# A change to a kernel

A Trainium2 kernel in Tile for eight cores. Each change is traced through the code before it is run; then its result is given, and at the end why.

## The inputs

From the reference program:

~~~python
kernel_name = 'mk_xattn_ffn_d1_seqx_r4_750c02'
~~~

The reference program's inputs, by name, type and shape, before any split over the cores:

~~~text
x: bfloat16 [16, 128, 512]
ctx_2048: bfloat16 [16, 128, 512]
L0_xattn_w_in: bfloat16 [384, 128]
L0_xattn_b_in: bfloat16 [384]
L0_xattn_w_out: bfloat16 [128, 128]
L0_xattn_b_out: bfloat16 [128]
L0_xattn_w_ct: bfloat16 [128, 128]
L0_xattn_b_ct: bfloat16 [128]
L0_ffn_Wr: bfloat16 [16, 512]
L0_ffn_bias: bfloat16 [16]
L0_ffn_Wg: bfloat16 [16, 512, 256]
L0_ffn_Wu: bfloat16 [16, 512, 256]
L0_ffn_Wd: bfloat16 [16, 256, 512]
L0_ffn_sWg: bfloat16 [512, 256]
L0_ffn_sWu: bfloat16 [512, 256]
L0_ffn_sWd: bfloat16 [256, 512]
~~~

## The kernel

This version passes the check below.

~~~python
from contextlib import ExitStack
import numpy as np
import ml_dtypes
import concourse.bass as bass
from concourse import mybir
import concourse.replica_groups as rg
BF = mybir.dt.bfloat16
F32 = mybir.dt.float32
FP16 = mybir.dt.float16
U32 = mybir.dt.uint32
I32 = mybir.dt.int32
AF = mybir.ActivationFunctionType
ALU = mybir.AluOpType
AX = mybir.AxisListType
ET = mybir.EngineType
SH = ("core_a", "core_b", "hbm")
NE = 16
CAP = 56
XW = 256 + CAP
HEADS = ((0, 0), (0, 1), (1, 0), (1, 1), (0, 2), (0, 3), (1, 2), (1, 3))
def input_shard_spec():
    return {"x": (SH, None, None), "ctx_2048": (SH, None, None)}
def _consts():
    c = np.zeros((128, 416), np.float32)
    c[:, 0:128] = np.eye(128)
    p = np.arange(128) % 64
    k = np.arange(64)
    c[:, 128:192] = k[None, :] >= p[:, None]
    c[:, 192:256] = k[None, :] <= p[:, None]
    c[:, 256:272] = np.arange(16)[None, :]
    c[:, 272:400] = np.triu(np.ones((128, 128)), 1)
    for n, (_, i) in enumerate(HEADS):
        c[32 * i:32 * i + 32, 400 + n] = 1
    return c.astype(ml_dtypes.bfloat16)
def _band():
    p, k = np.arange(128)[:, None], np.arange(256)[None, :]
    m = (k >= p) & (k <= p + 128)
    m = np.stack([m & (k >= 64), m, m & (k < 192)], axis=1)
    return np.where(m, 0.0, -1e30).astype(ml_dtypes.bfloat16)
def kernel(tc, ins, outs):
    nc = tc.nc
    out = outs[0]
    x_d, ctx_d = ins["x"], ins["ctx_2048"]
    PS = bass.MemoryType.PSUM
    with (
        tc.tile_pool(name="sb", bufs=1) as sb,
        tc.tile_pool(name="wk", bufs=2) as wk,
        tc.tile_pool(name="ps", bufs=1, space=PS) as ps,
        ExitStack() as stack,
    ):
        pool_a = tc.tile_pool(name="pa", bufs=1, space=PS)
        pa = pool_a.__enter__()
        def big():
            return pa.tile([128, 2, 512], F32, name="big", tag="big", bufs=2)
        def one_bank():
            return PB[0].tile([128, 512], F32, name="ob", tag="ob", bufs=4)
        def acc():
            return ps.tile([128, 2, 512], F32, name="acc", tag="acc", bufs=1)
        def gen(shape=(128, 512), dt=F32):
            return ps.tile(list(shape), dt, name="gen", tag="gen", bufs=2)
        x = [sb.tile([128, 512], BF, name=f"x{b}") for b in range(2)]
        wqp = sb.tile([128, 2, 2, 128], BF, name="wqp")
        rows = sb.tile([1, 384], BF, name="rows")
        w_in = ins["L0_xattn_w_in"]
        with tc.manual_schedule(engines={ET.SP, ET.Activation, ET.DVE}):
            nc.sync.dma_start(out=x[0][:], in_=x_d[0])
            nc.scalar.dma_start(out=rows[:], in_=ins["L0_xattn_b_in"].rearrange("(o n) -> o n", o=1))
            nc.vector.memset(wqp[:], 0.0)
            for i in range(4):
                (nc.scalar if i % 2 else nc.sync).dma_start(out=wqp[32 * i:32 * i + 16], in_=w_in[0:256, :].rearrange("(j a i d) e -> i d j a e", j=2, a=2, i=4)[i])
            nc.scalar.preload_act_table_set("exp_and_others")
        cst = sb.tile([128, 416], BF, name="cst")
        cd = nc.inline_tensor(_consts(), name="cst_blob")
        nc.sync.dma_start(out=cst[:], in_=cd[:, :])
        win = sb.tile([128, 128], BF, name="win")
        nc.sync.dma_start(out=win[:], in_=w_in[256:384, :])
        nc.sync.dma_start(out=x[1][:], in_=x_d[1])
        rbo, rbc, rfb = (sb.tile([1, l], BF, name=n) for n, l in (("rbo", 128), ("rbc", 128), ("rfb", 16)))
        for t, n in ((rbo, "L0_xattn_b_out"), (rbc, "L0_xattn_b_ct"), (rfb, "L0_ffn_bias")):
            nc.sync.dma_start(out=t[:], in_=ins[n].rearrange("(o n) -> o n", o=1))
        wout = sb.tile([128, 128], BF, name="wout")
        nc.sync.dma_start(out=wout[:], in_=ins["L0_xattn_w_out"][:, :])
        wct = sb.tile([128, 128], BF, name="wct")
        nc.sync.dma_start(out=wct[:], in_=ins["L0_xattn_w_ct"][:, :])
        wr = sb.tile([16, 512], BF, name="wr")
        nc.sync.dma_start(out=wr[:], in_=ins["L0_ffn_Wr"][:, :])
        iota = sb.tile([128, 256], FP16, name="iota")
        nc.sync.dma_start(out=iota[:], in_=nc.inline_tensor(np.tile(np.arange(256, dtype=np.float16), (128, 1)), name="iota_blob")[:, :])
        ctx = sb.tile([128, 2, 512], BF, name="ctx")
        nc.sync.dma_start(out=ctx[:], in_=ctx_d.rearrange("b e t -> e b t"))
        wg = [sb.tile([128, 4, 256], BF, name=f"wg{s}") for s in range(NE + 1)]
        wu = [sb.tile([128, 4, 256], BF, name=f"wu{s}") for s in range(NE + 1)]
        wd = [sb.tile([128, 2, 512], BF, name=f"wd{s}") for s in range(NE + 1)]
        for s in range(NE + 1):
            g_d = ins["L0_ffn_sWg"][:, :] if s == 0 else ins["L0_ffn_Wg"][s - 1]
            u_d = ins["L0_ffn_sWu"][:, :] if s == 0 else ins["L0_ffn_Wu"][s - 1]
            d_d = ins["L0_ffn_sWd"][:, :] if s == 0 else ins["L0_ffn_Wd"][s - 1]
            nc.sync.dma_start(out=wg[s][:], in_=g_d.rearrange("(c p) i -> p c i", p=128))
            nc.sync.dma_start(out=wu[s][:], in_=u_d.rearrange("(c p) i -> p c i", p=128))
            nc.sync.dma_start(out=wd[s][:], in_=d_d.rearrange("(c p) h -> p c h", p=128))
        ident = cst[:, 0:128]
        tri = cst[:, 128:256].rearrange("p (a c) -> p a c", a=2)
        iota16 = cst[:, 256:272]
        pre_m = cst[:, 272:400]
        hmask = cst[:, 400:408]
        hot = sb.tile([128, 128], BF, name="hot")
        nc.vector.memset(hot[:], 0.0)
        ones = sb.tile([128, 512], BF, name="ones")
        nc.vector.memset(ones[:], 1.0)
        nhalf = sb.tile([128, 1], F32, name="nhalf")
        nc.vector.memset(nhalf[:], -0.5)
        rpad = sb.tile([1, 8, 32], BF, name="rpad")
        nc.vector.memset(rpad[:], 0.0)
        one = ones[0:1, 0:1]
        xp = [sb.tile([128, 640], BF, name=f"xn{b}") for b in range(2)]
        xn = [t[:, 64:576] for t in xp]
        qqt = [[sb.tile([128, 1280], BF, name=f"qq{b}{k}", tag=f"qq{b}{k}") for k in range(4)] for b in range(2)]
        qq = [[t[:].rearrange("p (h c) -> p h c", h=2) for t in r] for r in qqt]
        vt = [sb.tile([128, 8, 4, 34], BF, name=f"v{b}") for b in range(2)]
        wop = sb.tile([128, 4, 2, 16], BF, name="wop")
        bvp = sb.tile([1, 128], BF, name="bvp")
        for b in range(2):
            for o in (0, 576):
                nc.gpsimd.memset(xp[b][:, o:o + 64], 0.0)
        def prep_qq(b):
            for k in range(4):
                for o in (0, 576):
                    nc.gpsimd.memset(qq[b][k][:, :, o:o + 64], 0.0)
        def prep_vt(b):
            nc.gpsimd.memset(vt[b][:], 0.0)
            for a in range(2):
                nc.gpsimd.memset(vt[b][64 * a:64 * a + 64, :, :, 17 * a + 16:17 * a + 17], 1.0)
        wM = [sb.tile([128, 4, 128], BF, name=f"wM{p}") for p in range(2)]
        bqz = sb.tile([128, 8], BF, name="bqz")
        wv = sb.tile([128, 128], BF, name="wv")
        woT = sb.tile([128, 128], BF, name="woT")
        cols = sb.tile([128, 8], F32, name="cols")
        colc = sb.tile([128, 2], F32, name="colc")
        bvb = sb.tile([128, 1], BF, name="bvb")
        colo = sb.tile([128, 1], F32, name="colo")
        wrT = sb.tile([128, 4, 16], BF, name="wrT")
        x1 = [sb.tile([128, 512], F32, name=f"x1{b}") for b in range(2)]
        xn2 = [sb.tile([128, 512], BF, name=f"xn2{b}") for b in range(2)]
        xT = [sb.tile([128, 4, 128], BF, name=f"xT{b}") for b in range(2)]
        Mh = [sb.tile([128, 16], BF, name=f"Mh{b}") for b in range(2)]
        Gh = [sb.tile([128, 16], BF, name=f"Gh{b}") for b in range(2)]
        Ak = [sb.tile([128, 256], BF, name=f"Ak{b}") for b in range(2)]
        Ss = [sb.tile([128, 256], BF, name=f"Ss{b}") for b in range(2)]
        dg = [sb.tile([128, 2, 128], BF, name=f"dg{b}") for b in range(2)]
        SwT = [sb.tile([128, 2, 128], BF, name=f"SwT{b}") for b in range(2)]
        orow = [sb.tile([1, 2, 16], I32, name=f"orow{b}") for b in range(2)]
        fl = sb.tile([1, 2, 18], F32, name="fl")
        recs = sb.tile([128, 2, 2, 2, 8, 1], F32, name="recs")
        bad = sb.tile([1, 1], I32, name="bad")
        res = [sb.tile([128, 512], BF, name=f"res{b}") for b in range(2)]
        every = sb.tile([128, 8, 2, 512], BF, name="every")
        wt = acc()
        OV, FO, PB = {}, {}, []
        def warm(n):
            for _ in range(n):
                nc.tensor.matmul(wt[:, 0], lhsT=hot[:], rhs=ones[:], start=True, stop=True)
        def heat(b):
            nc.tensor.matmul(OV[b][:, 0, 272:512], lhsT=hot[:], rhs=ones[:, 0:240], start=False, stop=False, skip_group_check=True)
        pb = {}
        def prep_m():
            for p in range(2):
                mp = pb["m", p] = big()
                for z in range(2):
                    i = 2 * p + z
                    r = slice(32 * i, 32 * i + 16)
                    for a in range(2):
                        nc.tensor.matmul(mp[:, z, a * 128:a * 128 + 128], lhsT=wqp[r, 0, a, :], rhs=wqp[r, 1, a, :], start=True, stop=True, tile_position=(32 * i, 0))
        def prep_mc(p):
            dst = wM[p][:].rearrange("p (a z) e -> p z a e", a=2)
            src = pb["m", p][:, :, 0:256].rearrange("p z (a e) -> p z a e", a=2)
            nc.scalar.copy(dst, src) if p else nc.vector.tensor_copy(dst, src)
        def prep_c(k):
            if k == 0:
                pb[0] = gen((128, 128), BF)
                nc.tensor.transpose(pb[0][:], wop[:].rearrange("o i a d -> o (i a d)"), ident)
            elif k == 1:
                nc.scalar.copy(woT[:], pb[0][:])
            elif k == 2:
                cp = pb[1] = gen((128, 2))
                nc.tensor.matmul(cp[:, 0:1], lhsT=bvp[:], rhs=one, start=True, stop=True)
                nc.tensor.matmul(cp[:, 1:2], lhsT=rbc[:], rhs=one, start=True, stop=True)
            elif k == 3:
                nc.scalar.copy(bvb[:], pb[1][:, 0:1])
                nc.scalar.copy(colc[:], pb[1][:])
            elif k == 4:
                cp2 = pb[2] = gen((128, 1))
                nc.tensor.matmul(cp2[:], lhsT=woT[:], rhs=bvb[:], start=True, stop=False)
                nc.tensor.matmul(cp2[:], lhsT=rbo[:], rhs=one, start=False, stop=True)
            elif k == 5:
                nc.scalar.copy(colo[:], pb[2][:])
            elif k == 6:
                tpr = pb[3] = gen((128, 4, 16), BF)
                for c in range(4):
                    nc.tensor.transpose(tpr[:, c], wr[:, c * 128:(c + 1) * 128], ident[0:16, 0:16])
            else:
                nc.scalar.copy(wrT[:], pb[3][:])
        def ln_stats(src):
            st = wk.tile([128, 6], F32, name="st", tag="st")
            nc.vector.bn_stats(st[:], src)
            return st
        def ln_rs(st):
            mv = wk.tile([128, 2], F32, name="mv", tag="mv")
            nc.vector.bn_aggr(mv[:], st[:])
            ve = wk.tile([128, 1], F32, name="ve", tag="ve")
            nc.vector.tensor_scalar(ve[:], mv[:, 1:2], 1e-5, None, op0=ALU.add)
            rs = wk.tile([128, 1], F32, name="rs", tag="rs")
            nc.gpsimd.tensor_tensor(rs[:], ve[:], nhalf[:], op=ALU.pow)
            return mv, rs
        def ln_apply(src, dst, mr):
            nc.vector.tensor_scalar(dst, src, mr[0][:, 0:1], mr[1][:], op0=ALU.subtract, op1=ALU.mult)
        def qq_mm(b, n, p_=None):
            p_ = gen()[:] if p_ is None else p_
            nc.tensor.matmul(p_, lhsT=wM[n // 4][:, n % 4], rhs=xn[b], start=True, stop=True)
            return p_
        def qq_cp(b, n, p_, eng):
            dst, bias = qq[b][n // 2][:, n % 2, 64:576], cols[:, n:n + 1]
            if eng == "A":
                nc.scalar.activation(dst, p_, AF.Identity, bias=bias)
            else:
                nc.vector.tensor_scalar(dst, p_, bias, None, op0=ALU.add)
        def v_mm(b, g):
            pv = gen()
            if g == 0:
                for j in range(4):
                    nc.tensor.matmul(pv[:, j * 128:j * 128 + 128], lhsT=xp[b][:, 64 + j * 128:192 + j * 128], rhs=wv[:], start=True, stop=True)
            else:
                for j in range(5):
                    c0, c1 = (64 if j == 0 else 0), (64 if j == 4 else 128)
                    nc.tensor.matmul(pv[:, j * 128 - 64 + c0:j * 128 - 64 + c1], lhsT=xp[b][:, j * 128:128 + j * 128], rhs=wv[:, c0:c1], start=True, stop=True)
            return pv
        def v_cp(b, g, pv):
            pvv = pv[:].rearrange("p (j a h d) -> p j a h d", j=4, a=2, h=4)
            for a in range(2):
                k = a if g == 0 else 1 - a
                (nc.scalar.copy if a and b == 0 else nc.vector.tensor_copy)(vt[b][64 * a:64 * a + 64, k::2, :, 17 * a:17 * a + 16], pvv[64 * a:64 * a + 64, :, k])
        es, scs = {}, {}
        def S(u):
            b, p, j = u // 8, (u // 4) % 2, u % 4
            sc = scs[u] = big()
            for l in range(2):
                kb = 2 * j + l
                for a in range(2):
                    nc.tensor.matmul(
                        sc[64 * a:64 * a + 64, l, 0:384],
                        lhsT=xp[b][:, 64 + kb * 64:128 + kb * 64],
                        rhs=qq[b][2 * p + a][:, :, kb * 64:kb * 64 + 192],
                        start=True, stop=True, tile_position=(0, 64 * a))
        def X(u):
            e = es[u] = wk.tile([128, 4, 192], BF, name="e", tag="e", bufs=4)
            nc.scalar.activation(e[:].rearrange("p (z l) c -> p z (l c)", z=2), scs[u][:, :, 0:384], AF.Exp, scale=0.25)
        def mask(u):
            ev = es[u][:].rearrange("p l (s c) -> p l s c", s=3)[:, :, 0::2, :]
            (nc.gpsimd if u % 2 and u > 4 else nc.vector).tensor_tensor(ev, ev, tri.unsqueeze(1).to_broadcast([128, 4, 2, 64]), op=ALU.mult)
        def AV(u):
            b, p, j = u // 8, (u // 4) % 2, u % 4
            if u % 8 == 0:
                OV[b] = acc()
            ov = OV[b][:, :, 0:272].rearrange("p i (j z c) -> p i j z c", j=4, z=2)
            first = j == 0
            half, full = ((0, j - 1, 0, 64, 64), (1, j + 1, 128, 0, 64)), ((0, j, 64, 0, 128), (1, j, 0, 0, 128))
            for cs in ((full, half) if j == 0 else (half, full)):
                for z in range(2):
                    for l, q, c0, m0, m in cs:
                        if not 0 <= q < 4:
                            continue
                        nc.tensor.matmul(
                            ov[m0:m0 + m, p, q, z, :],
                            lhsT=es[u][:, 2 * l + z, c0:c0 + m],
                            rhs=vt[b][:, 2 * j + l, 2 * p + z, :],
                            start=first, stop=False,
                            tile_position=(0, m0), skip_group_check=True)
                        first = False
        def tail(b):
            t = {}
            for g in range(2):
                t["on", g] = wk.tile([128, 2, 2, 4, 16], BF, name=f"on{g}", tag=f"on{g}")
            t["st"] = wk.tile([128, 2, 6], F32, name="st2", tag="st2")
            def norm(g):
                ov = OV[b][:, :, 0:272].rearrange("p i (g c) -> p i g c", c=17)[:, :, 8 * g:8 * g + 8, :]
                rec = recs[:, b, g]
                nc.vector.reciprocal(rec, ov[:, :, :, 16:17])
                for k in range(2):
                    nc.vector.tensor_tensor(t["on", g][:, k], ov[:, :, 4 * k:4 * k + 4, 0:16], rec[:, :, 4 * k:4 * k + 4].to_broadcast([128, 2, 4, 16]), op=ALU.mult)
            def trans_mm(h0, h1):
                tp = gen((128, 512), BF)
                for k in range(2 * h0, 2 * h1):
                    nc.tensor.transpose(tp[:, k * 128:(k + 1) * 128], t["on", k // 2][:, k % 2].rearrange("p i g d -> p (i g d)"), ident)
                t["tp", h0] = tp
            def trans_cp(h0, h1, eng="A"):
                c = slice(256 * h0, 256 * h1)
                t["oT", h0] = wk.tile([128, 512], BF, name="oT", tag="oT")
                (nc.scalar.copy if eng == "A" else nc.vector.tensor_copy)(t["oT", h0][:, c], t["tp", h0][:, c])
            def wo_mm(h0, h1):
                c = slice(256 * h0, 256 * h1)
                t["po", h0] = gen()
                nc.tensor.matmul(t["po", h0][:, c], lhsT=woT[:], rhs=t["oT", h0][:, c], start=True, stop=True)
            def wo_cp(h0, h1):
                c = slice(256 * h0, 256 * h1)
                t["y", h0] = wk.tile([128, 512], BF, name="y", tag="y")
                nc.scalar.activation(t["y", h0][:, c], t["po", h0][:, c], AF.Relu, bias=colo[:])
                nc.vector.tensor_tensor(t["y", h0][:, c], t["y", h0][:, c], ctx[:, b, c], op=ALU.mult)
            def wc_mm(h0, h1):
                c = slice(256 * h0, 256 * h1)
                t["pc", h0] = gen()
                nc.tensor.matmul(t["pc", h0][:, c], lhsT=wct[:], rhs=t["y", h0][:, c], start=True, stop=True)
            def wc_cp(h0, h1):
                c = slice(256 * h0, 256 * h1)
                nc.vector.scalar_tensor_tensor(x1[b][:, c], t["pc", h0][:, c], colc[:, 1:2], x[b][:, c], op0=ALU.add, op1=ALU.add)
                for g in range(h0, h1):
                    nc.vector.bn_stats(t["st"][:, g], x1[b][:, 256 * g:256 * g + 256])
            def ln2a():
                t["mr"] = ln_rs(t["st"])
            def ln2b():
                for g in range(2):
                    ln_apply(x1[b][:, g * 256:g * 256 + 256], xn2[b][:, g * 256:g * 256 + 256], t["mr"])
            def xt_mm():
                tp = t["xt"] = gen((128, 4, 128), BF)
                for c in range(4):
                    nc.tensor.transpose(tp[:, c], xn2[b][:, c * 128:(c + 1) * 128], ident)
            def xt_cp():
                nc.vector.tensor_copy(xT[b][:], t["xt"][:])
            def lg_mm():
                pl = t["pl"] = gen((128, 16))
                for c in range(4):
                    nc.tensor.matmul(pl[:], lhsT=xT[b][:, c], rhs=wrT[:, c], start=(c == 0), stop=False)
                nc.tensor.matmul(pl[:], lhsT=ones[0:1, 0:128], rhs=rfb[:], start=False, stop=True)
            def route():
                lg = wk.tile([128, 16], F32, name="lg", tag="lg")
                m8 = wk.tile([128, 8], F32, name="m8", tag="m8")
                nm = wk.tile([128, 1], F32, name="nm", tag="nm")
                ix = wk.tile([128, 8], U32, name="ix", tag="ix")
                ixf = t["ixf"] = wk.tile([128, 2], F32, name="ixf", tag="ixf")
                oh = wk.tile([128, 16], BF, name="oh", tag="oh")
                gt = wk.tile([128, 16], BF, name="gt", tag="gt")
                ex = wk.tile([128, 16], F32, name="ex", tag="ex")
                z = t["z"] = wk.tile([128, 1], F32, name="z", tag="z")
                e2 = t["e2"] = wk.tile([128, 1], F32, name="e2", tag="e2")
                def r3():
                    nc.vector.tensor_scalar(nm[:], m8[:, 0:1], -1.0, None, op0=ALU.mult)
                    nc.scalar.activation(ex[:], lg[:], AF.Exp, bias=nm[:], accum_out=z[:])
                    nc.scalar.activation(e2[:], m8[:, 1:2], AF.Exp, bias=nm[:])
                return [
                    lambda: nc.vector.tensor_copy(lg[:], t["pl"][:]),
                    lambda: nc.vector.max(m8[:], lg[:]),
                    lambda: nc.vector.max_index(ix[:], m8[:], lg[:]),
                    lambda: nc.vector.tensor_copy(ixf[:], ix[:, 0:2]),
                    r3,
                    lambda: nc.vector.tensor_scalar(gt[:], iota16, ixf[:, 0:1], None, op0=ALU.is_gt),
                    lambda: nc.vector.tensor_scalar(oh[:], iota16, ixf[:, 0:1], None, op0=ALU.is_equal),
                    lambda: nc.vector.scalar_tensor_tensor(Gh[b][:], iota16, ixf[:, 1:2], gt[:], op0=ALU.is_gt, op1=ALU.add),
                    lambda: nc.vector.scalar_tensor_tensor(Mh[b][:], iota16, ixf[:, 1:2], oh[:], op0=ALU.is_equal, op1=ALU.add),
                ]
            def weights():
                s = wk.tile([128, 1], F32, name="s", tag="s")
                w12 = t["w12"] = wk.tile([128, 3], F32, name="w12", tag="w12")
                nc.vector.scalar_tensor_tensor(s[:], t["z"][:], 1e-9, t["e2"][:], op0=ALU.mult, op1=ALU.add)
                nc.vector.tensor_scalar(s[:], s[:], 1.0, None, op0=ALU.add)
                nc.vector.reciprocal(w12[:, 2:3], s[:])
                nc.vector.tensor_tensor(w12[:, 1:2], w12[:, 2:3], t["e2"][:], op=ALU.mult)
                nc.vector.tensor_tensor(w12[:, 0:1], w12[:, 2:3], w12[:, 1:2], op=ALU.subtract)
                nc.vector.tensor_scalar(dg[b][:, 0], ident, w12[:, 0:1], None, op0=ALU.mult)
                nc.vector.tensor_scalar(dg[b][:, 1], ident, w12[:, 1:2], None, op0=ALU.mult)
            def slots_mm():
                sp = t["sp"] = gen((128, 64))
                nc.tensor.matmul(sp[:, 0:16], lhsT=ones[:, 0:128], rhs=Gh[b][:], start=True, stop=False)
                nc.tensor.matmul(sp[:, 0:16], lhsT=pre_m, rhs=Mh[b][:], start=False, stop=True)
                nc.tensor.matmul(sp[0:1, 32:48], lhsT=ones[:, 0:1], rhs=Gh[b][:], start=True, stop=True)
                nc.tensor.matmul(sp[0:1, 48:64], lhsT=ones[:, 0:1], rhs=Mh[b][:], start=True, stop=True)
            def slots():
                sl = wk.tile([128, 2], F32, name="sl", tag="sl")
                jk = wk.tile([128, 2, 16], F32, name="jk", tag="jk")
                for k in range(2):
                    nc.vector.scalar_tensor_tensor(jk[:, k], iota16, t["ixf"][:, k:k + 1], t["sp"][:, 0:16], op0=ALU.is_equal, op1=ALU.mult, accum_out=sl[:, k:k + 1])
                nc.vector.tensor_scalar(Ak[b][:], iota[:], sl[:, 0:1], None, op0=ALU.is_equal)
                nc.vector.scalar_tensor_tensor(Ss[b][:], iota[:], sl[:, 1:2], Ak[b][:], op0=ALU.is_equal, op1=ALU.add)
                nc.vector.tensor_copy(orow[b][:], t["sp"][0:1, 32:64].rearrange("p (a c) -> p a c", a=2))
            return locals()
        def swiglu(gv, uv, n):
            th = wk.tile([128, 512], F32, name="th", tag="th", bufs=1)
            a_ = wk.tile([128, 512], F32, name="a_", tag="a_", bufs=1)
            h_ = wk.tile([128, 512], BF, name="h_", tag="h_", bufs=4)
            nc.scalar.activation(th[:, 0:n], gv, AF.Tanh, scale=0.5)
            nc.vector.scalar_tensor_tensor(a_[:, 0:n], th[:, 0:n], 1.0, gv, op0=ALU.add, op1=ALU.mult)
            nc.vector.scalar_tensor_tensor(h_[:, 0:n], a_[:, 0:n], 0.5, uv, op0=ALU.mult, op1=ALU.mult)
            return h_
        def ffn(b):
            xg = [sb.tile([128, 1280], BF, name=f"xg{b}{k}", tag=f"qq{b}{k}")[:, 0:2 * XW].rearrange("p (c t) -> p c t", c=2) for k in range(2)]
            yT = sb.tile([128, 1280], BF, name=f"yT{b}", tag=f"qq{b}2")[:, 0:4 * XW].rearrange("p (c t) -> p c t", c=4)
            for k in range(2):
                nc.gpsimd.memset(xg[k][:, :, 256:XW], 0.0)
            hs = {}
            def gather_mm():
                xb = hs["xg"] = [one_bank(), one_bank()]
                for c in range(4):
                    nc.tensor.matmul(xb[c // 2][:, c % 2 * 256:c % 2 * 256 + 256], lhsT=xn2[b][:, c * 128:(c + 1) * 128], rhs=Ss[b][:], start=True, stop=True)
            def gather_cp():
                for k in range(2):
                    (nc.scalar.copy if k else nc.vector.tensor_copy)(xg[k][:, :, 0:256], hs["xg"][k][:].rearrange("p (c t) -> p c t", c=2))
            def shared_up():
                gu = hs["gs"] = one_bank()
                for gm, (w, m) in enumerate(((wg, 0), (wg, 1), (wu, 0), (wu, 1))):
                    for c in range(4):
                        nc.tensor.matmul(gu[:, gm * 128:gm * 128 + 128], lhsT=w[0][:, c, m * 128:(m + 1) * 128], rhs=xT[b][:, c], start=(c == 0), stop=(c == 3))
            def shared_act():
                hs["sh"] = swiglu(hs["gs"][:, 0:256], hs["gs"][:, 256:512], 256)
            def shared_dn():
                if not FO:
                    FO[0] = acc()
                for m in range(2):
                    nc.tensor.matmul(FO[0][:, b], lhsT=hs["sh"][:, m * 128:m * 128 + 128], rhs=wd[0][:, m], start=(m == 0), stop=False)
            def off(eng, e):
                if e % 4 == 0:
                    _, hs[eng] = nc.values_load_multi_w_load_instructions(
                        orow[b][0:1, 0, e:e + 4], engines=[eng], min_val=0, max_val=256,
                        skip_runtime_bounds_check_because="each offset is a prefix sum of 256 one-hot entries")
                return hs[eng][e % 4]
            def up(q):
                gu = one_bank()
                for k in range(2):
                    e = 2 * q + k
                    r = off(ET.PE, e)
                    for gm, (w, m) in enumerate(((wg, 0), (wg, 1), (wu, 0), (wu, 1))):
                        o = (4 * (gm // 2) + 2 * k + m) * CAP
                        for c in range(4):
                            nc.tensor.matmul(gu[:, o:o + CAP], lhsT=w[e + 1][:, c, m * 128:(m + 1) * 128], rhs=xg[c // 2][:, c % 2, bass.ds(r, CAP)], start=(c == 0), stop=(c == 3))
                hs[q] = swiglu(gu[:, 0:4 * CAP], gu[:, 4 * CAP:8 * CAP], 4 * CAP)
            def dn(q):
                yp = gen((128, 2, 4, CAP))
                for k in range(2):
                    e = 2 * q + k
                    for c in range(4):
                        for m in range(2):
                            nc.tensor.matmul(yp[:, k, c], lhsT=wd[e + 1][:, m, c * 128:(c + 1) * 128], rhs=hs[q][:, (2 * k + m) * CAP:(2 * k + m + 1) * CAP], start=(m == 0), stop=(m == 1))
                for k in range(2):
                    r = off(ET.Activation, 2 * q + k)
                    nc.scalar.copy(yT[:, :, bass.ds(r, CAP)], yp[:, k])
            def swt_mm():
                p_ = hs["sw"] = gen((128, 2, 128))
                for c in range(2):
                    for k, S_ in ((0, Ak), (1, Ss)):
                        nc.tensor.matmul(p_[:, c], lhsT=S_[b][:, c * 128:(c + 1) * 128], rhs=dg[b][:, k], start=(k == 0), stop=(k == 1))
            def swt_cp():
                nc.vector.tensor_copy(SwT[b][:], hs["sw"][:])
            def fin_t(c):
                tp = gen((128, 512), BF)
                for k in range(4):
                    nc.tensor.transpose(tp[:, k * 128:(k + 1) * 128], yT[:, k, c * 128:(c + 1) * 128], ident)
                y_ = hs["y", c] = wk.tile([128, 512], BF, name="y_", tag="y_", bufs=2)
                nc.vector.tensor_copy(y_[:], tp[:])
            def fin_c(c):
                nc.tensor.matmul(FO[0][:, b], lhsT=SwT[b][:, c], rhs=hs["y", c][:], start=False, stop=(c == 1))
                if c:
                    nc.vector.tensor_tensor(res[b][:], FO[0][:, b], x1[b][:], op=ALU.add)
            def U(*qs):
                for q in qs:
                    up(q)
            def D(*qs):
                for q in qs:
                    dn(q)
            return locals()
        hsg = {}
        def guard():
            rv = recs[:].rearrange("p b g i h o -> p (b g i h o)")
            lo = wk.tile([128, 64], F32, name="lo", tag="lo", bufs=1)
            nok = wk.tile([128, 2], F32, name="nok", tag="nok", bufs=1)
            nokb = wk.tile([128, 1], BF, name="nokb", tag="nokb", bufs=1)
            nc.vector.tensor_scalar(lo[:], rv, 1e25, None, op0=ALU.is_le)
            nc.vector.scalar_tensor_tensor(lo[:], rv, 1e-25, lo[:], op0=ALU.is_ge, op1=ALU.mult, accum_out=nok[:, 0:1])
            nc.vector.tensor_copy(nokb[:], nok[:, 0:1])
            hsg["nok"] = nokb
        def guard_c(b):
            nc.vector.scalar_tensor_tensor(fl[:, b, 0:16], orow[b][:, 1], float(CAP), ones[0:1, 0:16], op0=ALU.is_le, op1=ALU.mult, accum_out=fl[:, b, 16:17])
        def guard_mm():
            hsg["pn"] = gen((1, 1))
            nc.tensor.matmul(hsg["pn"][:], lhsT=hsg["nok"][:], rhs=ones[:, 0:1], start=True, stop=True)
        def guard_f():
            nc.vector.tensor_tensor(fl[:, 0, 17:18], fl[:, 0, 16:17], fl[:, 1, 16:17], op=ALU.mult)
            nc.vector.scalar_tensor_tensor(fl[:, 1, 17:18], hsg["pn"][:], 8192.0, fl[:, 0, 17:18], op0=ALU.is_equal, op1=ALU.mult)
            nc.vector.tensor_scalar(bad[:], fl[:, 1, 17:18], 255.5, None, op0=ALU.is_lt)
        def slow():
            def tmp(k, dt, *shape):
                t = sb.tile([128, 1280 if dt == BF else 640], dt, name=f"tmp{k}", tag=f"qq{k}")
                v = t[:, 0:int(np.prod(shape))]
                return v.rearrange("p (a c) -> p a c", a=shape[0]) if len(shape) == 2 else v
            band = tmp("10", BF, 3, 256)
            nc.sync.dma_start(out=band, in_=nc.inline_tensor(_band(), name="band_blob")[:, :, :])
            wm = []
            for b in range(2):
                T = tail(b)
                pv = [one_bank(), one_bank()]
                vv = tmp("11", BF, 5, 128)
                for w in range(5):
                    nc.tensor.matmul(pv[w // 4][:, w % 4 * 128:w % 4 * 128 + 128], lhsT=xp[b][:, w * 128:w * 128 + 128], rhs=wv[:], start=True, stop=True)
                nc.vector.tensor_copy(vv[:, 0:4], pv[0][:].rearrange("p (w c) -> p w c", w=4))
                nc.vector.tensor_copy(vv[:, 4], pv[1][:, 0:128])
                for n, (a, i) in enumerate(HEADS):
                    qh = tmp("12", BF, 512)
                    nc.vector.tensor_scalar(qh, qq_mm(b, n), cols[:, n:n + 1], None, op0=ALU.add)
                    for j in range(4):
                        sc = gen((128, 256))
                        nc.tensor.matmul(sc[:], lhsT=qh[:, j * 128:j * 128 + 128], rhs=xp[b][:, j * 128:j * 128 + 256], start=True, stop=True)
                        sm = tmp("13", F32, 256)
                        nc.vector.tensor_tensor(sm, sc[:], band[:, (0, 1, 1, 2)[j]], op=ALU.add)
                        c4 = wk.tile([128, 4], F32, name="c4", tag="c4")
                        nc.vector.reduce_max(c4[:, 0:1], sm, axis=AX.X)
                        nc.vector.tensor_scalar(c4[:, 1:2], c4[:, 0:1], -0.25, None, op0=ALU.mult)
                        eq = tmp("00", BF, 256)
                        nc.scalar.activation(eq, sm, AF.Exp, bias=c4[:, 1:2], scale=0.25, accum_out=c4[:, 2:3])
                        nc.vector.reciprocal(c4[:, 3:4], c4[:, 2:3])
                        tp = gen((128, 2, 128), BF)
                        for w in range(2):
                            nc.tensor.transpose(tp[:, w], eq[:, w * 128:w * 128 + 128], ident)
                        eT = tmp("01", BF, 2, 128)
                        nc.scalar.copy(eT, tp[:])
                        po = gen((128, 16))
                        for w in range(2):
                            nc.tensor.matmul(po[:], lhsT=eT[:, w], rhs=vv[:, j + w, a * 64 + i * 16:a * 64 + i * 16 + 16], start=(w == 0), stop=(w == 1))
                        on = T["t"]["on", j // 2][:, j % 2].rearrange("p i g d -> p (i g d)")
                        nc.vector.tensor_scalar(on[:, i * 32 + a * 16:i * 32 + a * 16 + 16], po[:], c4[:, 3:4], None, op0=ALU.mult)
                for f in ("trans_mm", "trans_cp", "wo_mm", "wo_cp", "wc_mm", "wc_cp"):
                    T[f](0, 2)
                for f in ("ln2a", "ln2b", "xt_mm", "xt_cp", "lg_mm"):
                    T[f]()
                for f in T["route"]():
                    f()
                T["weights"]()
                m2 = wk.tile([128, 2, 16], F32, name="m2", tag="m2")
                for k, c in ((0, 2), (1, 1)):
                    nc.vector.tensor_scalar(m2[:, k], iota16, T["t"]["ixf"][:, k:k + 1], T["t"]["w12"][:, c:c + 1], op0=ALU.is_equal, op1=ALU.mult)
                nc.vector.tensor_tensor(m2[:, 0], m2[:, 0], m2[:, 1], op=ALU.add)
                wm.append(m2)
            for s in range(NE + 1):
                gu = [one_bank(), one_bank()]
                for k, w in ((0, wg), (1, wu)):
                    for m in range(2):
                        for b in range(2):
                            for c in range(4):
                                nc.tensor.matmul(gu[k][:, m * 256 + b * 128:m * 256 + b * 128 + 128], lhsT=w[s][:, c, m * 128:(m + 1) * 128], rhs=xT[b][:, c], start=(c == 0), stop=(c == 3))
                h_ = swiglu(*(g[:] for g in gu), 512)
                for b in range(2):
                    yp = gen()
                    for m in range(2):
                        nc.tensor.matmul(yp[:], lhsT=h_[:, m * 256 + b * 128:m * 256 + b * 128 + 128], rhs=wd[s][:, m], start=(m == 0), stop=(m == 1))
                    nc.vector.scalar_tensor_tensor(x1[b][:], yp[:], wm[b][:, 0, s - 1:s] if s else 1.0, x1[b][:], op0=ALU.mult, op1=ALU.add)
            for b in range(2):
                nc.gpsimd.tensor_copy(res[b][:], x1[b][:])
        with tc.manual_schedule(engines={ET.PE, ET.Activation, ET.DVE, ET.Pool}):
            warm(5)
            prep_qq(0)
            prep_qq(1)
            st0 = ln_stats(x[0][:])
            mr0 = ln_rs(st0)
            prep_vt(0)
            prep_vt(1)
            nc.vector.tensor_copy(rpad[:, :, 0:16], rows[:, 0:128].rearrange("p (h d) -> p h d", h=8))
            prep_m()
            cp = gen((128, 2))
            for a in range(2):
                nc.tensor.matmul(cp[:, a:a + 1], lhsT=rpad[:, 4 * a:4 * a + 4, :], rhs=one, start=True, stop=True)
            warm(2)
            for p in range(2):
                nc.vector.tensor_tensor(bqz[:, 4 * p:4 * p + 4].rearrange("p (a z) -> p a z", a=2), cp[:].unsqueeze(2).to_broadcast([128, 2, 2]), hmask[:, 4 * p:4 * p + 4].rearrange("p (a z) -> p a z", a=2), op=ALU.mult)
            ln_apply(x[0][:], xn[0], mr0)
            prep_mc(0)
            prep_mc(1)
            cb = gen((128, 8))
            for m in range(8):
                nc.tensor.matmul(cb[:, m:m + 1], lhsT=wqp[:, 1, HEADS[m][0], :], rhs=bqz[:, m:m + 1], start=True, stop=True)
            nc.vector.tensor_copy(cols[:], cb[:])
            box = {}
            box["st"] = ln_stats(x[1][:])
            tpv = gen((128, 128), BF)
            nc.tensor.transpose(tpv[:], win[:], ident)
            nc.scalar.copy(wv[:], tpv[:])
            qa, qb = big(), big()
            for n in range(4):
                qq_mm(0, n, (qa, qb)[n // 2][:, n % 2])
            for n in range(4):
                qq_cp(0, n, (qa, qb)[n // 2][:, n % 2], "VVAA"[n])
            wt2 = acc()
            for n in range(4, 6):
                qq_mm(0, n, wt2[:, n % 2])
            q67 = [qq_mm(0, n) for n in (6, 7)]
            S(0)
            S(1)
            for n in range(4, 6):
                qq_cp(0, n, wt2[:, n % 2], "V")
            box["mr"] = ln_rs(box["st"])
            nc.gpsimd.tensor_copy(wop[:], wout[:].rearrange("o (a i d) -> o i a d", a=2, i=4))
            nc.gpsimd.tensor_copy(bvp[:].rearrange("o (i a d) -> o i a d", a=2, i=4), rows[:, 256:384].rearrange("o (a i d) -> o i a d", a=2, i=4))
            pe, pre, post = {}, {}, {}
            def at(d, u, f, *a):
                d.setdefault(u, []).append(lambda: f(*a))
            T0, T1 = tail(0), tail(1)
            at(post, 0, qq_cp, 0, 6, q67[0], "V")
            at(post, 0, qq_cp, 0, 7, q67[1], "A")
            for g in range(2):
                at(pe, 0, lambda g=g: box.__setitem__(("v", g), v_mm(0, g)))
                at(post, 1, lambda g=g: v_cp(0, g, box["v", g]))
            at(post, 1, lambda: ln_apply(x[1][:], xn[1], box["mr"]))
            for n in range(8):
                at(pe, 2 + n, lambda n=n: box.__setitem__(n, qq_mm(1, n)))
                at(post, 3 + n, lambda n=n: qq_cp(1, n, box[n], "AVAVAVAV"[n]))
            for g in range(2):
                at(pe, 6 + g, lambda g=g: box.__setitem__((1, g), v_mm(1, g)))
                at(post, 7 + g, lambda g=g: v_cp(1, g, box[1, g]))
            for k, u in ((0, 1), (2, 1), (4, 2), (6, 3)):
                at(pe, u, prep_c, k)
                at(post, u + 1, prep_c, k + 1)
            for g in range(2):
                at(post, 9, T0["norm"], g)
            at(pe, 10, T0["trans_mm"], 0, 2)
            at(post, 11, T0["trans_cp"], 0, 2, "V")
            at(pe, 11, T0["wo_mm"], 0, 2)
            at(post, 12, T0["wo_cp"], 0, 2)
            at(pe, 12, T0["wc_mm"], 0, 2)
            at(post, 13, T0["wc_cp"], 0, 2)
            at(post, 13, T0["ln2a"])
            at(post, 14, T0["ln2b"])
            at(pe, 14, T0["xt_mm"])
            at(post, 15, T0["xt_cp"])
            at(pe, 15, T0["lg_mm"])
            def go(d, u):
                for f in d.get(u, []):
                    f()
            for u in range(16):
                go(pre, u)
                X(u)
                mask(u)
                go(post, u)
                if u + 2 < 16:
                    S(u + 2)
                if u:
                    AV(u - 1)
                go(pe, u)
                if u >= 9:
                    heat((u - 1) // 8)
            AV(15)
            pool_a.__exit__(None, None, None)
            PB.append(stack.enter_context(tc.tile_pool(name="pb", bufs=1, space=PS)))
            F0 = ffn(0)
            r0 = T0["route"]()
            for f in r0:
                f()
            F0["shared_up"]()
            T1["norm"](0)
            T0["slots_mm"]()
            T1["trans_mm"](0, 1)
            T1["trans_cp"](0, 1)
            T0["slots"]()
            T1["wo_mm"](0, 1)
            F0["gather_mm"]()
            T1["norm"](1)
            F0["gather_cp"]()
            T1["wo_cp"](0, 1)
            T1["trans_mm"](1, 2)
            T1["trans_cp"](1, 2)
            F0["shared_act"]()
            F0["U"](0)
            T1["wc_mm"](0, 1)
            T1["wo_mm"](1, 2)
            T1["wc_cp"](0, 1)
            T1["wo_cp"](1, 2)
            F0["U"](1)
            T1["wc_mm"](1, 2)
            F0["shared_dn"]()
            T1["wc_cp"](1, 2)
            T1["ln2a"]()
            F0["U"](2)
            T1["ln2b"]()
            F0["D"](0)
            T1["xt_mm"]()
            T1["xt_cp"]()
            F0["U"](3)
            T1["lg_mm"]()
            for f in T1["route"]():
                f()
            F0["D"](1)
            F0["U"](4)
            T1["slots_mm"]()
            F0["D"](2)
            T1["slots"]()
            F1 = ffn(1)
            F0["U"](5)
            F1["gather_mm"]()
            F1["gather_cp"]()
            F0["D"](3)
            T0["weights"]()
            F0["U"](6)
            F1["shared_up"]()
            F0["D"](4)
            F0["swt_mm"]()
            F0["swt_cp"]()
            F1["shared_act"]()
            F0["U"](7)
            F0["D"](5)
            F1["shared_dn"]()
            F1["U"](0)
            F0["D"](6)
            F1["U"](1)
            F0["fin_t"](0)
            F0["D"](7)
            F1["U"](2)
            F0["fin_c"](0)
            F0["fin_t"](1)
            F1["D"](0)
            F0["fin_c"](1)
            F1["U"](3)
            F1["D"](1)
            T1["weights"]()
            F1["U"](4)
            F1["swt_mm"]()
            F1["swt_cp"]()
            F1["D"](2)
            guard()
            guard_c(0)
            F1["U"](5)
            F1["D"](3)
            guard_c(1)
            F1["U"](6)
            guard_mm()
            F1["D"](4)
            guard_f()
            F1["U"](7)
            F1["D"](5, 6)
            F1["fin_t"](0)
            F1["D"](7)
            F1["fin_c"](0)
            F1["fin_t"](1)
            F1["fin_c"](1)
            flag = nc.values_load(bad[0:1, 0:1], min_val=0, max_val=1, skip_runtime_bounds_check_because="the comparison that wrote it gives 0 or 1")
        with tc.If(flag != 0):
            slow()
        pid = nc.sync.partition_id()
        with tc.collective(replica_groups=[list(range(8))], shared_outs=[every[:]], sems=2) as cc:
            for arm in tc.SwitchCoreId(n=128, engines=[ET.Pool]):
                rank = arm.logical % 8
                dst = rg.PhysicalAddress.from_phys(rg.logical_to_physical_core_id(arm.logical - rank))
                dmask = rg.get_dma_mask_from_physical(arm.pa.phys, dst.phys)
                for b in range(2):
                    cc.remote_dma(every[:, rank, b], res[b][:], remote_sem=cc.sems[b], pid=dst.pnc, routing_id=dst.rid, dma_engine_mask=dmask)
                if rank == 0:
                    n = sum(bin(rg.get_dma_mask_from_physical(rg.logical_to_physical_core_id(arm.logical + r), dst.phys)).count("1") for r in range(8))
                    for b in range(2):
                        cc.wait_inc(cc.sems[b], n, acquire=[every[:, :, b]])
        with tc.If(pid == 0):
            ov = out.rearrange("(r b) e t -> b e r t", b=2)
            for b in range(2):
                nc.sync.dma_start(out=ov[b], in_=every[:, :, b])
~~~

## The check

Each version is built for the chip and then run in the instruction-level simulator with its race detector on. The run must end, and the outputs must be finite and agree with the reference within bounds. A version can fail by a data race, a semaphore race, a deadlock, NaN or inf, wrong values, a read of memory that it has not written, or a refusal by the build. The simulator fills memory that was never written with NaN and refuses most reads of bytes that still belong to an earlier tile. Tile gives a tile its slot at its first write; tiles of one tag take their slots in the order in which the code first writes them, while other ready work may be reordered; a deadlock over slots is found when the kernel is built.

## Change 1, to the kernel above

~~~diff
--- before.py
+++ after.py
@@ -62,13 +62,12 @@
         wqp = sb.tile([128, 2, 2, 128], BF, name="wqp")
         rows = sb.tile([1, 384], BF, name="rows")
         w_in = ins["L0_xattn_w_in"]
-        with tc.manual_schedule(engines={ET.SP, ET.Activation, ET.DVE}):
+        with tc.manual_schedule(engines={ET.SP}):
             nc.sync.dma_start(out=x[0][:], in_=x_d[0])
-            nc.scalar.dma_start(out=rows[:], in_=ins["L0_xattn_b_in"].rearrange("(o n) -> o n", o=1))
             nc.vector.memset(wqp[:], 0.0)
-            for i in range(4):
-                (nc.scalar if i % 2 else nc.sync).dma_start(out=wqp[32 * i:32 * i + 16], in_=w_in[0:256, :].rearrange("(j a i d) e -> i d j a e", j=2, a=2, i=4)[i])
-            nc.scalar.preload_act_table_set("exp_and_others")
+            nc.sync.dma_start(out=wqp[:].rearrange("(i q) j a e -> i q (j a) e", i=4)[:, 0:16], in_=w_in[0:256, :].rearrange("(c i d) e -> i d c e", c=4, i=4))
+            nc.sync.dma_start(out=rows[:], in_=ins["L0_xattn_b_in"].rearrange("(o n) -> o n", o=1))
+        nc.scalar.preload_act_table_set("exp_and_others")
         cst = sb.tile([128, 416], BF, name="cst")
         cd = nc.inline_tensor(_consts(), name="cst_blob")
         nc.sync.dma_start(out=cst[:], in_=cd[:, :])
~~~

### Trace

1. The diff, in order.
   - `manual_schedule(engines={ET.SP, ET.Activation, ET.DVE})` becomes `{ET.SP}`.
   - The `rows` load moves from `nc.scalar` to `nc.sync`, behind the weight load.
   - Four `wqp` loads, on alternating queues, become one `nc.sync` load. Its destination is `wqp[:].rearrange("(i q) j a e -> i q (j a) e", i=4)[:, 0:16]`, and its source is `w_in[0:256, :].rearrange("(c i d) e -> i d c e", c=4, i=4)`.
   - `preload_act_table_set` moves out of the block.
   - No PSUM tile, tag or shape changes.

2. Is the DVE memset still ordered before the weight load? `nc.vector.memset(wqp[:], 0.0)` writes all 128 partitions and the load writes a subset. Leaving DVE out of the manual set hands over the choice of order, not the dependency: Tile tracks write-after-write on `wqp` and generates the semaphore. The memset depends on nothing, so an SP queue stopped at this load is released. Neither a race nor a deadlock comes from this.

3. Does `rows` arrive before its readers? They are `nc.vector.tensor_copy(rpad[:, :, 0:16], rows[:, 0:128]...)` and the Pool copy into `bvp`. Both name the same tile and follow the load in program order, so each gets a wait on its completion. Moving queues alters only time.

4. Does the table preload matter where it now stands? It has no tile operand. The first Activation work in the later manual block is ordinary copies, `nc.scalar.copy(dst, src)` in `prep_mc(1)` among them; a preload at another place costs time, not values.

5. Do the source rows match the old ones? Before, row = j·128 + a·64 + i·16 + d. Now row = c·64 + i·16 + d with c = 2j + a, so the rows agree. First: i=0, d=0, c=0 is row 0. Middle: i=2, d=5, c=1 is 64+32+5 = 101, and the old form gives j=0, a=1, row 101. Last: i=3, d=15, c=3 is 192+48+15 = 255. Element counts are 4·16·4·128 = 32768 on both sides.

6. Does the destination reach the same partitions? One partition of `wqp` holds 2·2·128 = 512 bf16, or 1024 bytes. The old destination `wqp[32 * i:32 * i + 16]` has dim 0 stepping one partition with count 16. The new pattern has dim 0 = i, step 32 partitions, count 4; dim 1 = q, step one partition, count 16; then 512 elements. The two leading dims cannot merge, since 16 steps of one partition do not make 32.

7. So q is a non-leading dim that steps whole partitions. The Trainium skill's DMA page states that such an SBUF-side pattern builds and runs but mis-addresses: the partition comes from dim 0 only, and later steps run inside that partition's row. The exemption there is a destination walked through a shape register, and this one is static.

8. By that rule, i=0: q=0 lands in partition 0, bytes 0 to 1023 of `wqp`. q=1 lands in partition 0 at 1024 bytes past the start, outside the tile. q=15 lands at 15360 to 16383. i=1 to 3 repeat this in partitions 32, 64, 96. Partitions 1 to 15, 33 to 47 and so on keep the memset's zeros.

9. Who reads those? `prep_m` takes `wqp[r, 0, a, :]` and `wqp[r, 1, a, :]` with r = 32i to 32i+15. With one nonzero row in sixteen, the product keeps one of sixteen head dimensions. `wM` and then the scores, finite but wrong, follow; `cb` also reads `wqp[:, 1, ...]`. The rows are memset, so no unwritten read arises here.

10. What about the 15 KiB of spill per partition? It would strike neighbouring tiles of `sb`, whose own loads are not ordered with it since the tracker knows only `wqp`. Which neighbours depends on placement, not printed. An overwrite or a race there is possible; the wrong `wqp` does not depend on placement.

11. Could a flat reading of the pattern rescue it? A model that treats a step of one row as the next partition would put every value in its old place, as step 5 shows. The skill states the chip does not read it so. This remains the chief doubt, along with a builder that rejects the pattern.

12. Ranking: the mis-addressed `wqp` load comes on every schedule; clobbered neighbours or a race depend on placement; the schedule and queue changes are harmless. The expected outcome is finite outputs that disagree with the reference, because most query and key weight rows stay zero.

Verdict before the run: it gives wrong values (chance of passing: 36 in 100).

### Result

The version read memory that it had not written, or went out of bounds.

~~~text
concourse.bass_interp.WorkerFailure: Worker process crashed during simulation: 1 (exit code 1), 2 (exit code 1), 3 (exit code 1), 4 (exit code 1), 5 (exit code 1), 6 (exit code 1), 7 (exit code 1), 8 (exit code 1)
Worker 1 raised ValueError: wqp_108: access pattern [[16384, 4], [128, 64], [1, 128]] at element offset 0, with 2-byte elements, spans bytes [0, 16384) of each partition, counted from the tensor's first byte there, but the tensor's bytes there are [0, 1024). On trn2 a run past the end does not wrap into the next partition: it lands on whatever is allocated after the tensor in the same one. Keep the access inside the tensor, or allocate one tensor that covers the whole range
(The other workers' errors are in this exception's `raised`, and on stderr.)
~~~

## Trying a fix

Steps 7 and 8 found this fault. In wqp_108's pattern, [16384, 4] is i; q and (j a) merged into [128, 64]. With 128 two-byte elements each, that spans 16384 bytes against the tensor's 1024. A repair must keep q in dim 0, with one SP load per i.

~~~diff
--- before.py
+++ after.py
@@ -66,5 +66,6 @@
             nc.sync.dma_start(out=x[0][:], in_=x_d[0])
             nc.vector.memset(wqp[:], 0.0)
-            nc.sync.dma_start(out=wqp[:].rearrange("(i q) j a e -> i q (j a) e", i=4)[:, 0:16], in_=w_in[0:256, :].rearrange("(c i d) e -> i d c e", c=4, i=4))
+            for i in range(4):
+                nc.sync.dma_start(out=wqp[32 * i:32 * i + 16].rearrange("q j a e -> q (j a) e"), in_=w_in[0:256, :].rearrange("(c i d) e -> i d c e", c=4, i=4)[i])
             nc.sync.dma_start(out=rows[:], in_=ins["L0_xattn_b_in"].rearrange("(o n) -> o n", o=1))
         nc.scalar.preload_act_table_set("exp_and_others")
~~~

Each load now steps 16 partitions in dim 0 and covers 512 elements, exactly the 1024 bytes of a row. Four loads cover the same 64 partitions and source rows as the passing kernel. The remaining risk is a second fault hidden behind the first, from the reduced manual set or the moved table preload. Both were already built without complaint, and data dependencies still order the memset and the readers, so that risk is small. Chance of passing: 92 in 100.

The patched version passed the check.

The pass confirms that the message's fault is gone: the failing and the passing version differ only in this load. The check runs in the simulator, not on a chip. The patch cures the fault. It gives up the merge of four loads into one and keeps the SP-only set, the `rows` move and the preload move. "must keep q in dim 0, with one SP load per i" is too strong: the kernel before the change loaded two of the four i from `nc.scalar`.

## Why change 1 failed

The rule that decides the case is in the message and in the Trainium skill's DMA page: the partition comes from dim 0 alone, and later steps stay in that partition's row. Before the change each load took `wqp[32 * i:32 * i + 16]`, so Python chose the start partition and dim 0 stepped through the 16 rows.

On the chip the data would go wrong too: the DMA page reports such patterns, measured on trn2, landing in unrelated SBUF bytes.

The trace in hindsight. The cause was reached in steps 6 to 8. The wrong part is the ranking. Step 12 put wrong values first and called clobbered neighbours placement-dependent; step 10 treated the spill only as an overwrite or race. Step 8 saw the rows land outside the tile; the question not asked was whether the run refuses such an access as out of bounds. That needs no placement, and it is met before any value is compared. Step 9's "no unwritten read arises here" holds for the memset rows, but that result class also covers accesses out of bounds, which no step weighed. Step 11's flat reading is refuted by the message. Step 5's row recount stands: the patched version keeps that source, indexed by i, and passes. The spill of step 10 is the same fault, and the patched version does not have it.

To carry over. For the SBUF side of any DMA, merged or not, check that partitions are stepped by dim 0 only; a destination walked through a shape register is exempt. Compare the bytes that the later dims reach, counted from the pattern's start in the row, with the tile's row: a reach past the row is an out-of-bounds access, which this check meets before it compares values.
